# Cross-attention followed by a top-8 routed mixture-of-experts feed-forward layer

A Trainium2 kernel in raw Bass, and a series of changes to it. Each change is traced through the code, then its result is given.

For each tile of 128 tokens the kernel normalizes `x`, computes attention against the batch's context, adds the readout to `x`, normalizes again and routes each token to its top eight experts. It then builds a plan of steps for the experts, gathers token rows from the internal `table` with indirect DMAs, runs the gated feed-forward product of one expert per step and adds the results into `out` with indirect DMAs. Large products are done as three matmuls on float32r high and low parts, with the scalar engine writing the high parts and the vector engine the low parts. The five engines run separate instruction streams inside one block. Counting semaphores order the engines' accesses to the SBUF buffers and to the PSUM tensors such as `b_v`, `b_r` and `b_l`, which several stages share.

## The inputs

The reference program's inputs, by name, type and shape:

~~~text
x: float32 [4, 512, 512]
ctx_2048: float32 [4, 1024, 512]
mask_BxS2_bk0: bool [4, 1024]
L0_ffn_gate_weight: float32 [64, 512]
L0_ffn_gate_up_proj: float32 [64, 384, 512]
L0_ffn_down_proj: float32 [64, 512, 192]
L0_ffn_similarity: float32 [64, 64]
~~~

## The kernel

This version passes the check below. Parts that the changes do not touch are left out, as marked.

~~~python
from contextlib import ExitStack
import concourse.bass as bass
from concourse import mybir
F32, F32R, F16 = mybir.dt.float32, mybir.dt.float32r, mybir.dt.float16
I32, U32, U8 = mybir.dt.int32, mybir.dt.uint32, mybir.dt.uint8
ACT, ALU, AX = mybir.ActivationFunctionType, mybir.AluOpType, mybir.AxisListType
ds = bass.ds
P = 128
TOP, SEL = 8, 4
THRESH = 0.5
EPS = 1e-5
BIG = 1e30
ROUND = 12582912.0
FAR = 4096.0
def xattn_ffn(nc, x, ctx, ctxT, mask, gateT, w_in, w_out, sim, out):
    T, D = x.shape
    B, M, _ = ctx.shape
    E = gateT.shape[1]
    F2 = w_in.shape[2] // (D // P)
    F = F2 // 2
    FP = w_out.shape[1]
    NT = T // P
    TB = NT // B
    C = D // P
    MT = M // P
    FC = F // FP
    STEPS = T * TOP // P + E
    ROW = D + E
    WI, WO = C * F2, FC * D
    WE = WI + WO
    SCALE = float(D) ** -0.5
# ... lines 32 to 34 left out
    with ExitStack() as stack:
        def sb(name, shape, dt):
            return stack.enter_context(nc.sbuf_tensor(name, shape, dt))
        def ps(name, cols):
            return stack.enter_context(nc.psum_tensor(name, [P, cols], F32))
        def sem(name):
            return stack.enter_context(nc.semaphore(name))
        table = nc.dram_tensor("table", [T, ROW], F32, kind="Internal").ap()
        tt = table.rearrange("(t p) r -> t p r", p=P)
        CONSTS = 9
# ... lines 45 to 142 left out
        K_HI, K_LO, V_HI, V_LO = (split[:, i * C * M:(i + 1) * C * M] for i in range(4))
# ... lines 144 to 152 left out
        S = {n: sem(n) for n in plan_names}
        def chain(eng, name, state={}):
            def step(ins):
                key = id(S[name])
                state[key] = state.get(key, 0) + 1
                ins.then_inc(S[name], 1)
                eng.wait_ge(S[name], state[key])
            return step
        simd = sb("simd", [P, E], F32)
# ... lines 162 to 183 left out
        eqk = scores[:, 0:NT * TOP * TOP].rearrange("p (t k j) -> p t k j", t=NT, k=TOP)
        tri = sb("tri", [P, TOP, TOP], F32)
        seen = sb("seen", [P, NT * TOP], F32)
        tok1 = sb("tok1", [P, NT], F32)
        iota_hi = mask_bias[:].bitcast(F16)[:, 0:STEPS * TOP].rearrange("p (s k) -> p s k", k=TOP)
        iota_lo = xnT[:].rearrange("p c n -> p (c n)").bitcast(F16).rearrange("p (s k) -> p s k", k=TOP)
        lookm = weighed
        wf_sb = sb("wf_sb", [P, 2, E], F32)
        idx = sb("idx", [P, STEPS + 8], I32)
        idx_now = sb("idx_now", [P, 4], I32)
        idxf = sb("idxf", [P, STEPS + 8], F32)
        x_flat = x_all[:].rearrange("p t d -> p (t d)")
        xg = [x_flat[:, i * ROW:(i + 1) * ROW] for i in range(2)]
        xT_hi = [pT_hi[:, i * C:(i + 1) * C, :] for i in range(2)]
        xT_lo = [pT_lo[:, i * C:(i + 1) * C, :] for i in range(2)]
        act_g = x_flat[:, 2 * ROW:2 * ROW + F]
        hid = x_flat[:, 2 * ROW + F:2 * ROW + F2]
        hT_hi, hT_lo = qT_hi[:, 0:FC, :], qT_lo[:, 0:FC, :]
        y_sb = [probs[:, i * D:(i + 1) * D] for i in range(2)]
        uniq = x_all[0:E, 0:4, :].rearrange("p a b -> p (a b)")
        scan = x_all[0:E, 4:8, :].rearrange("p a b -> p (a b)")
        ones_w = x_all[0:E, 8:12, :].rearrange("p a b -> p (a b)")
        oh16 = x_all[:, 12:16, :].rearrange("p a b -> p (a b)").bitcast(F16)
        oh_hi = oh16[:, 0:STEPS * TOP].rearrange("p (s k) -> p s k", k=TOP)
        oh_lo = oh16[:, 2048:2048 + P * TOP].rearrange("p (s k) -> p s k", k=TOP)
        y_free = sem("y_free")
        idx_copied = sem("idx_copied")
        gathered = [sem("gathered0"), sem("gathered1")]
        scattered = [sem("scattered0"), sem("scattered1")]
        weights_loaded = sem("weights_loaded")
        weights_hi = sem("weights_hi")
        weights_lo = sem("weights_lo")
        x_transposed = sem("x_transposed")
        xT_hi_ready = sem("xT_hi_ready")
        xT_lo_ready = sem("xT_lo_ready")
        gate_up_done = sem("gate_up_done")
        silu_done = sem("silu_done")
        hid_ready = sem("hid_ready")
        h_transposed = sem("h_transposed")
        hT_hi_ready = sem("hT_hi_ready")
        hT_lo_ready = sem("hT_lo_ready")
        down_done = sem("down_done")
        y_ready = sem("y_ready")
        more_at = 400
        def raw_of(par):
            return raw[:, ds(par * WE, WI)], raw[0:FP, ds(par * WE + WI, WO)]
        def split_of(par, part):
            o = par * (2 * WE) + part * WE
            return split[:, ds(o, WI)], split[0:FP, ds(o + WI, WO)]
        def wait_alone(eng, semaphore, value):
            if not isinstance(value, int):
                value = eng.to_reg(value)
            eng.wait_ge(const_ready, CONSTS)
            eng.wait_ge(semaphore, value)
        block = stack.enter_context(nc.Block())
        @block.sync
        def _(sp):
            sp.dma_start(gate_w[:], gateT.rearrange("(c p) e -> p c e", p=P)).then_inc(small_loaded, 16)
            sp.dma_start(mask_u8[:], mask.rearrange("(a b) m -> a (b m)", a=1).broadcast_to([P, B * M])).then_inc(small_loaded, 16)
            sp.dma_start(simd[0:E, :], sim).then_inc(S["sim_loaded"], 16)
            sp.dma_start(simd[E:2 * E, :], sim).then_inc(S["sim_loaded"], 16)
            def load_batch(b, first):
                if not first:
                    wait_alone(sp, k_lo, b)
                    sp.wait_ge(k_loaded, b * 16)
                sp.dma_start(k_raw.rearrange("p (c m) -> p c m", c=C),
                             ctxT[ds(b, 1)].rearrange("a (c p) m -> p (a c) m", p=P)).then_inc(k_loaded, 16)
                if not first:
                    sp.wait_ge(v_lo, b)
                    sp.wait_ge(v_loaded, b * 16)
                sp.dma_start(v_raw.rearrange("p (j d) -> p j d", j=MT),
                             ctx[ds(b, 1)].rearrange("a (j p) d -> p (a j) d", p=P)).then_inc(v_loaded, 16)
            def load_x(t, first):
                if not first:
                    sp.wait_ge(x_loaded, t * 16)
                sp.dma_start(x_all[:, t, :], xt[t]).then_inc(x_loaded, 16)
            def store_tile(t, first):
                ready, stored = t + 1, t * 16
                if not isinstance(t, int):
                    ready, stored = sp.to_reg(ready), sp.to_reg(stored)
                sp.wait_ge(x1_ready, ready)
                if not first:
                    sp.wait_ge(x1_stored, stored)
                sp.dma_start(out[ds(t * P, P), :], x_all[:, t, :]).then_inc(x1_stored, 16)
                sp.wait_ge(xn_ready, t + 1)
                sp.dma_start(table[ds(t * P, P), 0:D], xn[:]).then_inc(xn_stored, 16)
            load_batch(0, True)
            load_x(0, True)
            for t in range(1, NT):
                load_x(t, False)
            load_batch(1, False)
            for t in range(TB):
                store_tile(t, t == 0)
            with sp.Fori(2, B) as b:
                load_batch(b, False)
                for j in range(TB):
                    store_tile((b - 1) * TB + j, False)
            for t in range((B - 1) * TB, NT):
                store_tile(t, False)
            def load_expert(e):
                i, o = raw_of(e % 2)
                sp.dma_start(i, w_in[ds(e, 1)].rearrange("a p n -> p (a n)")).then_inc(weights_loaded, 16)
                sp.dma_start(o, w_out[ds(e, 1)].rearrange("a p n -> p (a n)")).then_inc(weights_loaded, 16)
            sp.wait_ge(k_lo, B)
            sp.wait_ge(v_lo, B)
            load_expert(0)
            for t in range(NT):
                sp.wait_ge(S["wf_saved"], t + 1)
                if t:
                    sp.wait_ge(S["wf_stored"], 16 * t)
                sp.dma_start(tt[t][:, D:ROW], wf_sb[:, t % 2, :]).then_inc(S["wf_stored"], 16)
            sp.wait_ge(weights_loaded, 32)
            load_expert(1)
            with sp.Fori(1, E // 2) as i:
                for par in range(2):
                    e = 2 * i + par
                    wait_alone(sp, weights_lo, 4 * i + 2 * par - 2 if False else 4 * i + 2 * par - 2)
                    sp.wait_ge(weights_loaded, 32 * (2 * i + par))
                    ri, ro = raw_of(par)
                    sp.dma_start(ri, w_in[ds(e, 1)].rearrange("a p n -> p (a n)")).then_inc(weights_loaded, 16)
                    sp.dma_start(ro, w_out[ds(e, 1)].rearrange("a p n -> p (a n)")).then_inc(weights_loaded, 16)
        @block.gpsimd
        def _(pool):
            g = nc.gpsimd
            g.iota(iota_e[:], pattern=[[1, E]], base=0, channel_multiplier=0, allow_small_or_imprecise_dtypes=True).then_inc(const_ready, 1)
            g.memset(ones[:], 1.0).then_inc(const_ready, 1)
            pool.wait_ge(const_ready, 2)
            g.affine_select(out=ident[:], in_=ones[:], compare_op=ALU.is_equal, fill=0.0, base=0,
                            pattern=[[-1, P]], channel_multiplier=1).then_inc(const_ready, 1)
            g.iota(iota_s[:], pattern=[[1, 200]], base=0, channel_multiplier=0,
                   allow_small_or_imprecise_dtypes=True).then_inc(const_ready, 1)
            g.iota(tok1[:], pattern=[[P, NT]], base=1, channel_multiplier=1,
                   allow_small_or_imprecise_dtypes=True).then_inc(const_ready, 1)
            g.iota(pe_id[:, 0:1], pattern=[[0, 1]], base=0, channel_multiplier=1,
                   allow_small_or_imprecise_dtypes=True).then_inc(const_ready, 1)
            g.affine_select(out=lower[:], in_=ones[0:E, 0:E], compare_op=ALU.is_gt, fill=0.0, base=0,
                            pattern=[[1, E]], channel_multiplier=-1).then_inc(const_ready, 1)
            g.affine_select(out=tri[:], in_=ones[:, 0:TOP * TOP].rearrange("p (a b) -> p a b", a=TOP),
                            compare_op=ALU.is_gt, fill=0.0, base=0,
                            pattern=[[1, TOP], [-1, TOP]], channel_multiplier=0).then_inc(const_ready, 1)
            g.affine_select(out=csel[:], in_=ones[0:E, 0:2], compare_op=ALU.is_ge, fill=0.0, base=E - 1,
                            pattern=[[-1, 2]], channel_multiplier=-1).then_inc(const_ready, 1)
            def gather(s, par):
                g.indirect_dma_start(out=xg[par], out_offset=None, in_=table,
                                     in_offset=bass.IndirectOffsetOnAxis(ap=idx[:, s:s + 1], axis=0),
                                     bounds_check=bound, oob_is_err=False).then_inc(gathered[par], 16)
            g.memset(neg_half[:], -0.5).then_inc(half_ready, 1)
            pool.wait_ge(half_ready, 1)
            for n in range(2 * NT):
                pool.wait_ge(mv_done, n + 1)
                if n:
                    pool.wait_ge(xn_ready if n % 2 == 0 else xq_ready, (n + 1) // 2)
                g.tensor_scalar(var_eps[:], mv[:, 1:2], EPS, None, ALU.add).then_inc(var_done, 1)
                pool.wait_ge(var_done, n + 1)
                g.tensor_tensor(rstd[:], var_eps[:], neg_half[:], ALU.pow).then_inc(rstd_done, 1)
            pool.wait_ge(c12_saved, NT)
            g.iota(iota_hi, pattern=[[1, STEPS], [0, TOP]], base=0, channel_multiplier=0,
                   allow_small_or_imprecise_dtypes=True).then_inc(S["iota_ready"], 1)
            g.iota(iota_lo, pattern=[[1, P], [0, TOP]], base=0, channel_multiplier=0,
                   allow_small_or_imprecise_dtypes=True).then_inc(S["iota_ready"], 1)
            bound = pool.to_reg(T - 1)
            pool.wait_ge(S["idx_ready"], 1)
            pool.wait_ge(S["wf_stored"], 16 * NT)
            pool.wait_ge(xn_stored, 16 * NT)
            pool.wait_ge(x1_stored, 16 * NT)
            gather(0, 0)
            gather(1, 1)
            def pair(i, first):
                for par in range(2):
# ... lines 353 to 356 left out
                    g.indirect_dma_start(out=xg[par], out_offset=None, in_=table,
                                         in_offset=bass.IndirectOffsetOnAxis(ap=idx_now[:, par:par + 1], axis=0),
                                         bounds_check=bound, oob_is_err=False).then_inc(gathered[par], 16)
                    if not first or par:
                        wait_alone(pool, scattered[0], 16 * i + 16 * par)
                    if not first:
                        wait_alone(pool, scattered[1], 16 * i)
                    g.sem_inc(y_free, 1)
# ... lines 365 to 367 left out
                    g.indirect_dma_start(out=out, out_offset=bass.IndirectOffsetOnAxis(ap=idx_now[:, 2 + par:3 + par], axis=0),
                                         in_=y_sb[par], in_offset=None, bounds_check=bound, oob_is_err=False,
                                         compute_op=ALU.add).then_inc(scattered[par], 16)
            pool.wait_ge(S["plan_saved"], 3)
# ... lines 372 to 376 left out
            for par in range(2):
                pool.wait_ge(scattered[par], 16 * more + 16)
                pool.wait_ge(gathered[par], 16 * more + 32)
        @block.scalar
        def _(act):
            a = nc.scalar
            def split_batch(b, first):
                act.wait_ge(k_loaded, 16 * (b + 1))
                if not first:
                    act.wait_ge(scores_done, TB * b)
                a.copy(K_HI, k_raw).then_inc(k_hi, 1)
                act.wait_ge(v_loaded, 16 * (b + 1))
                if not first:
                    act.wait_ge(readout_done, TB * b)
                a.copy(V_HI, v_raw).then_inc(v_hi, 1)
            def front(t, first):
                act.wait_ge(q_transposed, t + 1)
                if not first:
                    act.wait_ge(scores_done, t)
                a.copy(qT_hi[:].rearrange("p c n -> p (c n)"), b_q[:]).then_inc(qT_hi_ready, 1)
            def softmax(t, first):
                act.wait_ge(neg_max_done, t + 1)
                if not first:
                    act.wait_ge(p_transposed, t)
                a.activation(probs[:], scores[:], ACT.Exp, bias=neg_max[:, 0:1], accum_out=row_sum[:, 0:1]).then_inc(probs_ready, 1)
            def back(t, first):
                act.wait_ge(p_transposed, t + 1)
                if not first:
                    act.wait_ge(readout_done, t)
                a.copy(pT_hi[:].rearrange("p c n -> p (c n)"), b_p[:]).then_inc(pT_hi_ready, 1)
            def router(t, first):
                act.wait_ge(xn_transposed, t + 1)
                if not first:
                    act.wait_ge(logits_done, t)
                a.copy(xnT[:].rearrange("p c n -> p (c n)"), b_r[:]).then_inc(xnT_ready, 1)
                act.wait_ge(r_neg_done, t + 1)
                a.activation(r_exp[:], b_l[:, 0:E], ACT.Exp, bias=r_neg[:, 0:1], accum_out=r_sum[:, 0:1]).then_inc(r_exp_done, 1)
                act.wait_ge(probs_ready, 1)
                act.wait_ge(route_transposed, 2 * t + 2)
                a.copy(w12T[:, ds(t * P, P)], b_l[:, 256:384]).then_inc(w12_saved, 1)
            split_batch(0, True)
            for t in range(NT):
                if t % TB == 0 and t:
                    split_batch(t // TB, False)
                front(t, t == 0)
                softmax(t, t == 0)
                back(t, t == 0)
                router(t, t == 0)
            for t in range(NT):
                act.wait_ge(S["look_done"], t + 1)
                if t >= 2:
                    act.wait_ge(S["wf_stored"], 16 * (t - 1))
                a.copy(wf_sb[:, t % 2, :], (b_v, b_r)[t % 2][:, P:P + E]).then_inc(S["wf_saved"], 1)
            def split_hi(par, e1, first):
                act.wait_ge(weights_loaded, 32 * e1)
                (ri, ro), (hi_i, hi_o) = raw_of(par), split_of(par, 0)
                a.copy(hi_i, ri).then_inc(weights_hi, 1)
                a.copy(hi_o, ro).then_inc(weights_hi, 1)
            def xT(s, par):
                act.wait_ge(x_transposed, s + 1)
                a.copy(xT_hi[par].rearrange("p c n -> p (c n)"), b_q[:]).then_inc(xT_hi_ready, 1)
            def silu(s):
                act.wait_ge(gate_up_done, s + 1)
                a.activation(act_g, b_r[:, 0:F], ACT.Silu).then_inc(silu_done, 1)
            def hT(s, first):
                act.wait_ge(h_transposed, s + 1)
                a.copy(hT_hi[0:FP].rearrange("p c n -> p (c n)"), b_v[0:FP, 0:FC * P]).then_inc(hT_hi_ready, 1)
            def y(s, par):
                act.wait_ge(down_done, s + 2)
                act.wait_ge(y_free, s + 1)
                a.copy(y_sb[par], b_s[:, 0:D]).then_inc(y_ready, 1)
            def next_expert(s):
                split_it = act.value_load(plan[1:2, ds(200 + s, 1)], min_val=0, max_val=1)
                with act.If(split_it > 0):
                    e = act.value_load(plan[0:1, ds(s, 1)], min_val=0, max_val=E - 1)
                    act.wait_ge(const_ready, CONSTS)
                    act.wait_ge(down_done, s + 1)
                    act.wait_ge(weights_loaded, 32 * e + 64)
                    par = (e + 1) % 2
                    (ri, ro), (hi_i, hi_o) = raw_of(par), split_of(par, 0)
                    a.copy(hi_i, ri).then_inc(weights_hi, 1)
                    a.copy(hi_o, ro).then_inc(weights_hi, 1)
# ... lines 459 to 479 left out
        def _(pe):
            m = nc.tensor
            def split_product(o, left, right, n):
                last = None
                for j in range(n):
                    for k, (l, r) in enumerate(((0, 0), (0, 1), (1, 0))):
                        last = m.matmul(o, left[l](j), right[r](j), start=(j == 0 and k == 0), stop=(j == n - 1 and k == 2))
                return last
            def transposes(o, src, n):
                for j in range(n):
                    last = m.transpose(o[:, j * P:(j + 1) * P], src[:, j * P:(j + 1) * P], ident[:])
                return last
            def front(t, b, first):
                pe.wait_ge(xq_ready, t + 1)
                if not first:
                    pe.wait_ge(qT_lo_ready, t)
                transposes(b_q, xq, C).then_inc(q_transposed, 1)
                pe.wait_ge(k_lo, b + 1)
                pe.wait_ge(qT_lo_ready, t + 1)
                if not first:
                    pe.wait_ge(biased, t)
                for n in range(M // 512):
                    last = split_product(b_s[:, n * 512:(n + 1) * 512],
                                         (lambda j: qT_hi[:, j, :], lambda j: qT_lo[:, j, :]),
                                         (lambda j: kh[:, j, n * 512:(n + 1) * 512], lambda j: kl[:, j, n * 512:(n + 1) * 512]), C)
                last.then_inc(scores_done, 1)
            def back(t, b, first):
                pe.wait_ge(probs_ready, t + 1)
                if not first:
                    pe.wait_ge(pT_lo_ready, t)
                transposes(b_p, probs, MT).then_inc(p_transposed, 1)
                pe.wait_ge(v_lo, b + 1)
                pe.wait_ge(pT_lo_ready, t + 1)
                if not first:
                    pe.wait_ge(x1_ready, t)
                split_product(b_v[:, 0:D], (lambda j: pT_hi[:, j, :], lambda j: pT_lo[:, j, :]),
                              (lambda j: vh[:, j, :], lambda j: vl[:, j, :]), MT).then_inc(readout_done, 1)
            def router(t, first):
                pe.wait_ge(xn_ready, t + 1)
                if not first:
                    pe.wait_ge(xnT_ready, t)
                transposes(b_r, xn, C).then_inc(xn_transposed, 1)
                pe.wait_ge(small_loaded, 32)
                pe.wait_ge(xnT_ready, t + 1)
                if not first:
                    pe.wait_ge(w12_saved, t)
                    pe.wait_ge(c12_saved, t)
                for j in range(C):
                    last = m.matmul(b_l[:, 0:E], xnT[:, j, :], gate_w[:, j, :], start=(j == 0), stop=(j == C - 1))
                last.then_inc(logits_done, 1)
                pe.wait_ge(chosen_ready, t + 1)
                pe.wait_ge(r_exp_done, t + 1)
                ch = chosen[:, t].rearrange("p k h e -> p k (h e)")
                for k in range(SEL):
                    last = m.matmul(b_l[:, P:2 * P], ch[:, k, :], ident16[:], start=(k == 0), stop=(k == SEL - 1))
                last.then_inc(route_transposed, 1)
                pe.wait_ge(w12_ready, t + 1)
                pe.wait_ge(c12_saved, t + 1)
                m.transpose(b_l[:, 256:384], w12[:].rearrange("p h e -> p (h e)"), ident[:]).then_inc(route_transposed, 1)
            pe.wait_ge(const_ready, CONSTS)
            pe.wait_ge(ident_f16, 1)
            for t in range(NT):
                front(t, t // TB, t == 0)
                back(t, t // TB, t == 0)
                router(t, t == 0)
            pe.wait_ge(w12_saved, NT)
            pe.wait_ge(S["prim_done"], 1)
            m.matmul(b_q[:, 0:E], p64[0:E, :], ident[0:E, 0:E], start=True, stop=True)
            m.matmul(b_q[:, E:E + 1], dup[0:E, :], pcol[0:E, :], start=True, stop=True).then_inc(S["bsel_done"], 1)
            pe.wait_ge(S["map_done"], 2)
            m.transpose(b_r[0:E, 0:P], ir[:], ident[:]).then_inc(S["irT_done"], 1)
            for n in range(T // 512):
                o = (b_s, b_p)[n // 2][0:E, (n % 2) * 512:(n % 2 + 1) * 512]
                m.matmul(o, ir16[:], c12T[:, n * 512:(n + 1) * 512], start=True, stop=True).then_inc(S["cf_done"], 1)
            pe.wait_ge(S["total_done"], 1)
            m.matmul(b_q[0:E, 128:129], lower[:], stepsE[:, 0:1], start=True, stop=True)
            m.matmul(b_q[0:1, 132:133], stepsE[:, 0:1], ones[0:E, 0:1], start=True, stop=True).then_inc(S["bases_done"], 1)
            pe.wait_ge(S["plan_done"], 1)
            m.matmul(b_l[0:2, 0:400], csel[:], cmp[:].rearrange("e a s -> e (a s)"), start=True, stop=True).then_inc(S["bsel2_done"], 1)
            pe.wait_ge(S["irT_saved"], 1)
            pe.wait_ge(S["slots_done"], 1)
            for t in range(NT):
                o = (b_v, b_r)[t % 2]
                if t >= 2:
                    pe.wait_ge(S["look_done"], t - 1)
                    pe.wait_ge(S["wf_saved"], t - 1)
                m.matmul(o[:, 0:P], uniq[:, t * P:(t + 1) * P], irT[:], start=True, stop=True)
                m.matmul(o[:, P:P + E], w12T[:, t * P:(t + 1) * P], ir[:], start=True, stop=True).then_inc(S["ff_done"], 1)
            pe.wait_ge(S["plan_saved"], 3)
            for t in range(NT):
# ... lines 570 to 574 left out
            def x_transpose(s, par, nth):
                pe.wait_ge(xT_lo_ready, s) if nth else None
                pe.wait_ge(gathered[par], nth)
                transposes(b_q, xg[par], C).then_inc(x_transposed, 1)
            def gate_up(s, par):
                e = pe.value_load(plan[0:1, ds(s, 1)], min_val=0, max_val=E - 1)
                pe.wait_ge(weights_lo, 2 * e + 2)
                pe.wait_ge(xT_lo_ready, s + 1)
                wh, wl = split_of(e % 2, 0)[0], split_of(e % 2, 1)[0]
                base = (e % 2) * (2 * WE)
                split_product(b_r[:, 0:F2], (lambda j: xT_hi[par][:, j, :], lambda j: xT_lo[par][:, j, :]),
                              (lambda j: split[:, ds(base + j * F2, F2)], lambda j: split[:, ds(base + WE + j * F2, F2)]), C).then_inc(gate_up_done, 1)
            def h_transpose(s):
                pe.wait_ge(hid_ready, s + 1)
                for j in range(FC):
                    last = m.transpose(b_v[0:FP, j * P:(j + 1) * P], hid[:, j * FP:(j + 1) * FP], ident[:])
                last.then_inc(h_transposed, 1)
            def down(s):
                e = pe.value_load(plan[0:1, ds(s, 1)], min_val=0, max_val=E - 1)
                base = (e % 2) * (2 * WE) + WI
                pe.wait_ge(hT_lo_ready, s + 1)
                pe.wait_ge(y_ready, s)
                split_product(b_s[:, 0:D], (lambda j: hT_hi[0:FP, j, :], lambda j: hT_lo[0:FP, j, :]),
                              (lambda j: split[0:FP, ds(base + j * D, D)], lambda j: split[0:FP, ds(base + WE + j * D, D)]), FC).then_inc(down_done, 1)
            pe.sem_inc(down_done, 1)
            pe.wait_ge(S["idx_ready"], 1)
            pe.wait_ge(gathered[0], 16)
            transposes(b_q, xg[0], C).then_inc(x_transposed, 1)
            pe.wait_ge(gathered[1], 16)
            pe.wait_ge(xT_lo_ready, 1)
            transposes(b_q, xg[1], C).then_inc(x_transposed, 1)
# ... lines 606 to 608 left out
            with pe.Fori(0, more) as i:
                for par in range(2):
                    s = 2 * i + par + 1
                    pe.wait_ge(gathered[par], 16 * i + 32)
                    pe.wait_ge(xT_lo_ready, 2 * i + par + 2)
                    transposes(b_q, xg[par], C).then_inc(x_transposed, 1)
# ... lines 615 to 622 left out
        def _(dve):
            v = nc.vector
            def layer_norm(src, dst, n, first, ready, dst_free):
                v.bn_stats(stats[:], src).then_inc(stats_done, 1)
                dve.wait_ge(stats_done, n + 1)
                v.bn_aggr(mv[:], stats[:]).then_inc(mv_done, 1)
                dve.wait_ge(mv_done, n + 1)
                for s_, n_ in dst_free:
                    dve.wait_ge(s_, n_)
                dve.wait_ge(rstd_done, n + 1)
                v.tensor_scalar(dst, src, mv[:, 0:1], rstd[:, 0:1], ALU.subtract, ALU.mult).then_inc(ready, 1)
            def split_batch(b, first):
                dve.wait_ge(k_hi, b + 1)
                v.tensor_tensor(K_LO, k_raw, K_HI, ALU.subtract).then_inc(k_lo, 1)
                dve.wait_ge(v_hi, b + 1)
                v.tensor_tensor(V_LO, v_raw, V_HI, ALU.subtract).then_inc(v_lo, 1)
                if first:
                    dve.wait_ge(small_loaded, 32)
                else:
                    dve.wait_ge(biased, TB * b)
                v.tensor_scalar(mask_bias[:], mask_u8[:, ds(b * M, M)], BIG, -BIG, ALU.mult, ALU.add).then_inc(bias_ready, 1)
            def front(t, b, first):
                dve.wait_ge(x_loaded, 16 * (t + 1))
                layer_norm(x_all[:, t, :], xq[:], 2 * t, first, xq_ready, [] if first else [(q_transposed, t)])
                dve.wait_ge(qT_hi_ready, t + 1)
                v.tensor_tensor(qT_lo[:].rearrange("p c n -> p (c n)"), b_q[:], qT_hi[:].rearrange("p c n -> p (c n)"), ALU.subtract).then_inc(qT_lo_ready, 1)
                dve.wait_ge(scores_done, t + 1)
                dve.wait_ge(bias_ready, b + 1)
                if not first:
                    dve.wait_ge(probs_ready, t)
                v.scalar_tensor_tensor(out=scores[:], in0=b_s[:], scalar=SCALE, in1=mask_bias[:], op0=ALU.mult, op1=ALU.add).then_inc(biased, 1)
                dve.wait_ge(biased, t + 1)
                v.tensor_reduce(neg_max[:], scores[:], AX.X, ALU.max, negate=True).then_inc(neg_max_done, 1)
            def back(t, b, first):
                dve.wait_ge(probs_ready, t + 1)
                v.reciprocal(row_inv[:, 0:1], row_sum[:]).then_inc(inv_done, 1)
                dve.wait_ge(inv_done, t + 1)
                v.tensor_tensor(row_inv[:, 1:2], row_inv[:, 0:1], valid[:, ds(b, 1)], ALU.mult).then_inc(inv_valid, 1)
                dve.wait_ge(pT_hi_ready, t + 1)
                v.tensor_tensor(pT_lo[:].rearrange("p c n -> p (c n)"), b_p[:], pT_hi[:].rearrange("p c n -> p (c n)"), ALU.subtract).then_inc(pT_lo_ready, 1)
                dve.wait_ge(inv_valid, t + 1)
                dve.wait_ge(readout_done, t + 1)
                xs = x_all[:, t, :]
                v.scalar_tensor_tensor(out=xs, in0=b_v[:, 0:D], scalar=row_inv[:, 1:2], in1=xs, op0=ALU.mult, op1=ALU.add).then_inc(x1_ready, 1)
                dve.wait_ge(x1_ready, t + 1)
                layer_norm(xs, xn[:], 2 * t + 1, first, xn_ready, [] if first else [(xn_stored, 16 * t), (xn_transposed, t)])
            def router(t, first):
                dve.wait_ge(logits_done, t + 1)
                v.tensor_reduce(r_neg[:], b_l[:, 0:E], AX.X, ALU.max, negate=True).then_inc(r_neg_done, 1)
                dve.wait_ge(r_exp_done, t + 1)
                base = 8 * t
                v.reciprocal(r_sum[:, 1:2], r_sum[:, 0:1]).then_inc(r_step, 1)
                dve.wait_ge(r_step, base + 1)
                v.tensor_scalar(r_probs[:], r_exp[:], r_sum[:, 1:2], None, ALU.mult).then_inc(r_step, 1)
                dve.wait_ge(r_step, base + 2)
                v.max(top_val[:], r_probs[:]).then_inc(r_step, 1)
                dve.wait_ge(r_step, base + 3)
                v.max_index(top_idx[:], top_val[:], r_probs[:]).then_inc(r_step, 1)
                v.tensor_reduce(r_sum[:, 2:3], top_val[:], AX.X, ALU.add).then_inc(r_step, 1)
                dve.wait_ge(r_step, base + 5)
                v.tensor_copy(top_e[:], top_idx[:]).then_inc(r_step, 1)
                v.reciprocal(r_sum[:, 3:4], r_sum[:, 2:3]).then_inc(r_step, 1)
                dve.wait_ge(r_step, base + 7)
                v.tensor_scalar(top_w[:], top_val[:], r_sum[:, 3:4], None, ALU.mult).then_inc(r_step, 1)
                v.tensor_tensor(chosen[:, t], iota_e[:].unsqueeze(1).unsqueeze(1).broadcast_to([P, SEL, 2, E]),
                                top_e[:].rearrange("p (h k) -> p k h", h=2).unsqueeze(3).broadcast_to([P, SEL, 2, E]), ALU.is_equal).then_inc(chosen_ready, 1)
                dve.wait_ge(r_step, base + 8)
                dve.wait_ge(chosen_ready, t + 1)
                v.tensor_tensor(weighed[:], chosen[:, t], top_w[:].rearrange("p (h k) -> p k h", h=2).unsqueeze(3).broadcast_to([P, SEL, 2, E]), ALU.mult).then_inc(w_step, 1)
                dve.wait_ge(w_step, t + 1)
                if not first:
                    dve.wait_ge(route_transposed, 2 * t)
                v.tensor_reduce(w12[:], weighed[:].rearrange("p k h e -> p h e k"), AX.X, ALU.add).then_inc(w12_ready, 1)
                dve.wait_ge(route_transposed, 2 * t + 1)
                v.tensor_copy(c12T[:, ds(t * P, P)], b_l[:, P:2 * P]).then_inc(c12_saved, 1)
            dve.wait_ge(const_ready, CONSTS)
            v.tensor_copy(ident16[:], ident[:]).then_inc(ident_f16, 1)
            dve.wait_ge(small_loaded, 32)
            v.tensor_reduce(valid[:], mask_u8[:].rearrange("p (b m) -> p b m", b=B), AX.X, ALU.max).then_inc(valid_ready, 1)
            split_batch(0, True)
            for t in range(NT):
                if t % TB == 0 and t:
                    split_batch(t // TB, False)
                front(t, t // TB, t == 0)
                back(t, t // TB, t == 0)
                router(t, t == 0)
            step = chain(dve, "map_step")
            step(v.tensor_scalar(pe_id[:, 1:2], pe_id[:, 0:1], float(E), None, ALU.is_ge))
            step(v.scalar_tensor_tensor(out=pe_id[:, 2:3], in0=pe_id[:, 1:2], scalar=-float(E), in1=pe_id[:, 0:1], op0=ALU.mult, op1=ALU.add))
            step(v.tensor_copy(dup[0:E, 0:E], ident[0:E, 0:E]))
            step(v.tensor_copy(dup[0:E, E:P], ident[0:E, 0:E]))
            step(v.memset(ones_w, 1.0))
            dve.wait_ge(c12_saved, NT)
            step(v.tensor_reduce(reroute[:, 3:4], c12T[:], AX.X, ALU.max))
            step(v.tensor_scalar(pcol[:], reroute[:, 3:4], 0.0, None, ALU.is_gt))
# ... lines 718 to 740 left out
            for n in range(T // 512):
# ... lines 742 to 747 left out
                v.tensor_tensor_scan(out=scan[:, c], data0=ones_w[:, c], data1=uniq[:, c],
                                     initial=0.0 if n == 0 else scan[:, n * 512 - 1:n * 512], op0=ALU.mult, op1=ALU.add).then_inc(S["scan_done"], 1)
            dve.wait_ge(S["scan_done"], T // 512)
            step(v.tensor_scalar(stepsE[:, 1:2], scan[:, T - 1:T], 1.0 / P, 0.5 - 0.5 / P, ALU.mult, ALU.add))
# ... lines 752 to 765 left out
            for t in range(NT):
                dve.wait_ge(S["ff_done"], t + 1)
                ff = (b_v, b_r)[t % 2][:, 0:P].unsqueeze(1).broadcast_to([P, SEL, P])
                v.tensor_tensor(lookm[:].rearrange("p k h e -> p k (h e)"), chosen[:, t].rearrange("p k h e -> p k (h e)"), ff, ALU.mult).then_inc(S["look_done"], 1)
                dve.wait_ge(S["look_done"], t + 1)
                v.tensor_reduce(slots[:, t * TOP:(t + 1) * TOP], lookm[:].rearrange("p k h e -> p (k h) e"), AX.X, ALU.add).then_inc(S["g_ready"], 1)
                dve.wait_ge(S["g_ready"], t + 1)
# ... lines 773 to 795 left out
            def split_lo(par):
                (ri, ro), (hi_i, hi_o), (lo_i, lo_o) = raw_of(par), split_of(par, 0), split_of(par, 1)
                v.tensor_tensor(lo_i, ri, hi_i, ALU.subtract).then_inc(weights_lo, 1)
                v.tensor_tensor(lo_o, ro, hi_o, ALU.subtract).then_inc(weights_lo, 1)
            def xT(s, par):
                dve.wait_ge(xT_hi_ready, s + 1)
                v.tensor_tensor(xT_lo[par].rearrange("p c n -> p (c n)"), b_q[:], xT_hi[par].rearrange("p c n -> p (c n)"), ALU.subtract).then_inc(xT_lo_ready, 1)
            def hidden(s, par):
                e = dve.value_load(plan[0:1, ds(s, 1)], min_val=0, max_val=E - 1)
                dve.wait_ge(silu_done, s + 1)
                v.scalar_tensor_tensor(out=hid, in0=act_g, scalar=xg[par][:, ds(e + D, 1)], in1=b_r[:, F:F2], op0=ALU.mult, op1=ALU.mult).then_inc(hid_ready, 1)
            def hT(s):
                dve.wait_ge(hT_hi_ready, s + 1)
                v.tensor_tensor(hT_lo[0:FP].rearrange("p c n -> p (c n)"), b_v[0:FP, 0:FC * P], hT_hi[0:FP].rearrange("p c n -> p (c n)"), ALU.subtract).then_inc(hT_lo_ready, 1)
            def next_expert(s):
                split_it = dve.value_load(plan[1:2, ds(200 + s, 1)], min_val=0, max_val=1)
                with dve.If(split_it > 0):
                    e = dve.value_load(plan[0:1, ds(s, 1)], min_val=0, max_val=E - 1)
                    dve.wait_ge(weights_hi, 2 * e + 4)
                    split_lo((e + 1) % 2)
# ... lines 816 to 832 left out
_INS = ["x", "ctx", "ctxT", "mask", "gateT", "w_in", "w_out", "sim"]
def kernel(x, ctx_2048, mask_BxS2_bk0, L0_ffn_gate_weight, L0_ffn_gate_up_proj, L0_ffn_down_proj, L0_ffn_similarity):
# ... lines 835 to 837 left out
    def con(a):
        return np.ascontiguousarray(a)
# ... lines 840 to 842 left out
    F = down.shape[2]
# ... lines 844 to 854 left out
    args = [nc.dram_tensor(n, arrays[n].shape, mybir.dt.from_np(arrays[n].dtype), kind="ExternalInput").ap() for n in _INS]
    out = nc.dram_tensor("out", list(arrays["x"].shape), F32, kind="ExternalOutput").ap()
# ... lines 857 to 860 left out
~~~

## The check

Each version is built for the chip and then run in the instruction-level simulator with its race detector on. The run must end, and the outputs must be finite and agree with the reference within bounds. A version can fail by a data race (a PSUM bank conflict among them), a semaphore race, a deadlock, NaN or inf, wrong values, a read of memory that it has not written, or a refusal by the build. The simulator fills memory that was never written with NaN and refuses most reads of bytes that still belong to an earlier tile.

## Change 1, to the kernel above

~~~diff
--- before.py
+++ after.py
@@ -423,7 +423,7 @@
                 back(t, t == 0)
                 router(t, t == 0)
             for t in range(NT):
-                act.wait_ge(S["look_done"], t + 1)
+                act.wait_ge(S["ff_done"], t + 1)
                 if t >= 2:
                     act.wait_ge(S["wf_stored"], 16 * (t - 1))
                 a.copy(wf_sb[:, t % 2, :], (b_v, b_r)[t % 2][:, P:P + E]).then_inc(S["wf_saved"], 1)
~~~

The scalar engine's copy into `wf_sb` now waits for `ff_done` at `t + 1` instead of `look_done` at `t + 1`. Two things are to be checked: whether that copy and the vector engine's read of `ff` are kept from accessing one bank of `b_v` or `b_r` together, and whether the tensor engine refills that bank only after both readers of tile `t` have finished.

For tile `t` the tensor engine fills `(b_v, b_r)[t % 2]` with two matmuls, into columns `0:P` and `P:P + E`, and the second adds 1 to `ff_done`. The vector engine waits for `ff_done` at `t + 1`, and its `tensor_tensor` reads the first 128 columns as `ff`. The scalar engine's copy now waits for the same count and reads the next `E` columns. At tile 0 that is its only wait. `b_v[:, 0:D]` elsewhere takes single matmul outputs, so both ranges lie in one bank, and both reads cover all 128 partitions. One increment releases both engines, and neither waits for the other.

The refill is guarded. For `t >= 2` the tensor engine waits for `look_done` and `wf_saved` at `t - 1`, so before tile 2 both readers of tile 0 have signalled.

That guard does not separate the two readers. The Trainium skill's page "PSUM — Partial Sum Buffer" forbids two engines on one bank and quadrant at once, reads against reads included. At tile 0 the two reads of `b_v` are unordered, which is a data race.

Verdict: it fails with a data race.

Result: the version failed with a data race.

~~~text
PsumBankConflict: PSUM bank conflict (core 0): Activation READ(b_v) and the earlier DVE READ(b_v) both use PSUM bank 5, partitions 0-31, and nothing orders them: the earlier instruction is DVE instruction #479 and engine Activation is only synchronized with DVE instructions through #473. Two engines may not access one 2048-byte PSUM bank within the same 32-partition quadrant at the same time, reads included and whether or not their bytes overlap (here partitions 0-127 on DVE and 0-127 on Activation): the bank is one single-ported RAM per partition and the hardware does not arbitrate. On trn2 the NEFF runs to completion and NRT reports TRAINIUM_NC_ERROR_TYPE_PSUM_COLLISION (NRT_EXEC_COMPLETED_WITH_ERR, code 1004), a colliding read can return corrupted data and a colliding Activation or DVE write is mostly dropped; measured for every pairing of a PE write, an Activation read or write and a DVE read or write in one block, clean across quadrants and across banks. Order the two with a semaphore wait, or put them on different banks. (neuron-cc's scheduler fences such pairs, in a pass concourse does not run; Tile serializes the accesses to each PSUM bank.)
[cut]
~~~

## Change 2, to the kernel above

~~~diff
--- before.py
+++ after.py
@@ -232,7 +232,7 @@
             return split[:, ds(o, WI)], split[0:FP, ds(o + WI, WO)]
         def wait_alone(eng, semaphore, value):
             if not isinstance(value, int):
-                value = eng.to_reg(value)
+                value = eng.snap(value)
             eng.wait_ge(const_ready, CONSTS)
             eng.wait_ge(semaphore, value)
         block = stack.enter_context(nc.Block())
@@ -258,12 +258,9 @@
                     sp.wait_ge(x_loaded, t * 16)
                 sp.dma_start(x_all[:, t, :], xt[t]).then_inc(x_loaded, 16)
             def store_tile(t, first):
-                ready, stored = t + 1, t * 16
-                if not isinstance(t, int):
-                    ready, stored = sp.to_reg(ready), sp.to_reg(stored)
-                sp.wait_ge(x1_ready, ready)
-                if not first:
-                    sp.wait_ge(x1_stored, stored)
+                wait_alone(sp, x1_ready, t + 1)
+                if not first:
+                    sp.wait_ge(x1_stored, t * 16)
                 sp.dma_start(out[ds(t * P, P), :], x_all[:, t, :]).then_inc(x1_stored, 16)
                 sp.wait_ge(xn_ready, t + 1)
                 sp.dma_start(table[ds(t * P, P), 0:D], xn[:]).then_inc(xn_stored, 16)
~~~

The change makes `wait_alone` call `eng.snap` instead of `eng.to_reg`, and `store_tile` now uses `wait_alone` for `x1_ready` and passes `t * 16` directly for `x1_stored`. Two things are to be checked: whether each snapped threshold is computed from the current iteration's loop variable, and whether the `x1_stored` wait in `store_tile` compares against the intended count both inside and outside `Fori`.

In `wait_alone` a value that is not an `int` goes through `eng.snap(value)` where the call stands. `store_tile((b - 1) * TB + j, False)` is called in the body of `sp.Fori(2, B)`, so the expression `t + 1` is evaluated from `b` on each pass. The vector engine adds 1 to `x1_ready` per tile, so `t + 1` means that tile `t` is written. The calls on `k_lo` and `weights_lo` that take a loop value also stand in their loop bodies, and those on `scattered` stand in `pair`, which receives `i`. `store_tile` now waits for `const_ready` at 9 as well. Nine gpsimd instructions at the head of that stream supply the count, and `load_batch(1, False)` has already passed the same wait on the sync engine.

Each store adds 16 to `x1_stored`, so `t * 16` requires the `t` earlier stores to be complete. In the unrolled loops `t` is an integer, and tile 0 skips the wait. Inside `Fori`, `t * 16` is an expression in `b`, as is the threshold `t + 1` on `xn_ready` in the same function. The first looped tile is `TB`, with threshold `16 * TB` after `TB` stores. The last is `(B - 1) * TB - 1`, and the tail begins at the next tile.

Verdict: it passes the check.

Result: the version passed the check.

## Change 3, to the kernel above

~~~diff
--- before.py
+++ after.py
@@ -297,7 +297,7 @@
             with sp.Fori(1, E // 2) as i:
                 for par in range(2):
                     e = 2 * i + par
-                    wait_alone(sp, weights_lo, 4 * i + 2 * par - 2 if False else 4 * i + 2 * par - 2)
+                    wait_alone(sp, weights_lo, 6 * i + 3 * par - 3)
                     sp.wait_ge(weights_loaded, 32 * (2 * i + par))
                     ri, ro = raw_of(par)
                     sp.dma_start(ri, w_in[ds(e, 1)].rearrange("a p n -> p (a n)")).then_inc(weights_loaded, 16)
~~~

The `weights_lo` threshold before loading expert `e` in the sync loop becomes `6 * i + 3 * par - 3` instead of `4 * i + 2 * par - 2`. Two things are to be checked: whether `weights_lo` can reach each threshold using only experts loaded before `e`, and whether passing the wait means that the half of `raw` being overwritten has no reader left.

Each expert adds 32 to `weights_loaded` through two DMAs, 2 to `weights_hi` through two scalar copies and 2 to `weights_lo` in `split_lo`. With `e = 2 * i + par` the new threshold is 3e - 3. Before expert e is loaded, only experts 0 to e - 1 can be split, which gives at most 2e. Expert 2 needs 3 of 4 and expert 3 needs 6 of 6. Expert 4, at `i` = 2 and `par` = 0, needs 9 of 8.

Expert e overwrites the half of `raw` that held expert e - 2. The last reader of that half is the second subtraction in `split_lo`, which brings `weights_lo` to 2e - 2. For every e from 2 on, 3e - 3 is at least that, so no reader is left.

The circle closes at expert 4. The sync engine waits for `weights_lo` at 9 while it stands at 8. In `next_expert` with `e` = 3 the vector engine waits for `weights_hi` at 10, which stands at 8. The scalar copies that would raise it wait for `weights_loaded` at 160, which stands at 128. The missing 32 come from the load that the sync engine is holding back.

Verdict: it deadlocks.

Result: the version deadlocked.

~~~text
DeadlockException: Deadlock detected!
simulate(): machine quiescent with 5 timeline(s) still parked — deadlock:
  Core 0: DVE waits for ACT, ACT waits for SP, SP waits for DVE.
  The program has branches, so an instruction said to be still to come may never run.
  Core 0: DVE is stuck at I-5348 (FusedRegOps, just before kernel.py:798): weights_hi (Sem190) is 8 and must be >= 10. ACT I-1147 (TensorCopy, kernel.py:457) adds 1 on each pass of its loop, and ACT is stuck in that loop at I-5247; 3 more instructions would add to it.
  Core 0: ACT is stuck at I-5247 (FusedRegOps, just before kernel.py:457): weights_loaded (Sem189) is 128 and must be >= 160. SP I-333 (DMACopy, kernel.py:303) adds 16 on each pass of its loop, and SP is stuck in that loop at I-5212; 3 more instructions would add to it.
[cut]
~~~
